# A change to a kernel

A Trainium2 kernel in raw Bass. Each change is traced through the code before it is run; then its result is given, and at the end why.

## The inputs

From the reference program:

~~~python
kernel_name = 'mk_adj_resnorm_d4_adj_r2_8a01af'
~~~

The reference program's inputs, by name, type and shape:

~~~text
x: float32 [128, 64, 256]
adj: int32 [64, 64]
L0_gnn_W_heads: float32 [4, 256, 256]
L0_gnn_a_heads: float32 [4, 512]
L0_gnn_W_out: float32 [1024, 256]
L0_gnn_a_out: float32 [512]
L0_gnn_w1: float32 [256, 256]
L0_gnn_b1: float32 [256]
L0_gnn_w2: float32 [256, 256]
L0_gnn_b2: float32 [256]
L0_gnn_ln_gamma: float32 [256]
L0_gnn_ln_beta: float32 [256]
L1_gnn_Wq: float32 [256, 256]
L1_gnn_bq: float32 [256]
L1_gnn_Wk: float32 [256, 256]
L1_gnn_bk: float32 [256]
L1_gnn_Wv: float32 [256, 256]
L1_gnn_bv: float32 [256]
L1_gnn_Wo: float32 [256, 256]
L1_gnn_bo: float32 [256]
L2_gnn_W: float32 [256, 512]
L2_gnn_b: float32 [256]
L3_gnn_W: float32 [256, 128]
L3_gnn_a: float32 [2, 128, 1]
~~~

## The kernel

This version passes the check below. Parts that the changes do not touch are left out, as marked.

~~~python
from contextlib import ExitStack
import concourse.bass as bass
from concourse import mybir
F32 = mybir.dt.float32
F32R = mybir.dt.float32r
F16 = mybir.dt.float16
I32 = mybir.dt.int32
ALU = mybir.AluOpType
ACT = mybir.ActivationFunctionType
AX_X = mybir.AxisListType.X
P = 128
NODES = 64
D = 256
C = D // P
T = 2
G = T * P
H0 = 4
H1 = 8
HC = 4
DH = D // H1
D3 = 128
BIG = -(2.0 ** 100)
EPS = 1e-5
MAGIC = float(0x5F3759DF)
ORDER = "FL" * 25
def take(first, later):
    at, done = {"F": 0, "L": 0}, {"F": 0, "L": 0}
    stream = {"F": first, "L": later}
    for k in ORDER:
        at[k] += 1
        while done[k] < at[k]:
            done[k] = next(stream[k], 99)
    assert min(done.values()) == 99, done
def alone(parts):
    for _ in parts:
        pass
class Banks:
    def __init__(self, tensor, full, free, uses):
        self.tensor, self.full, self.free, self.uses = tensor, full, free, uses
        self.n = len(full)
    def per_group(self, b):
        return (self.uses - b + self.n - 1) // self.n
    def bank(self, u):
        return self.tensor[:, u % self.n, :]
    def before(self, g, u):
        return g * self.per_group(u % self.n) + u // self.n + 1
    def acquire(self, pe, g, u):
        pe.wait_ge(self.free[u % self.n], self.before(g, u))
    def arrived(self, eng, g, u):
        eng.wait_ge(self.full[u % self.n], self.before(g, u))
    def evacuated(self, eng, g, u):
        eng.wait_ge(self.free[u % self.n], self.before(g, u) + 1)
    def filled(self, ins, u):
        ins.then_inc(self.full[u % self.n], 1)
    def release(self, ins, u):
        ins.then_inc(self.free[u % self.n], 1)
class Chain:
    def __init__(self, eng, sem, per_group):
        self.eng, self.sem, self.per_group = eng, sem, per_group
    def start(self, g):
        self.base, self.n = g * self.per_group, 0
    def add(self, ins):
        self.n += 1
        ins.then_inc(self.sem, 1)
    def link(self, ins):
        self.add(ins)
        self.eng.wait_ge(self.sem, self.base + self.n)
    def end(self):
        assert self.n == self.per_group, (self.n, self.per_group)
def build_program(nc, io):
    groups = io["x"].shape[0] // G
    with ExitStack() as ctx:
        def sb(name, shape, dt):
            return ctx.enter_context(nc.sbuf_tensor(name, shape, dt))
        def sem(name):
            return ctx.enter_context(nc.semaphore(name))
        def pair(name, shape):
            return sb(name + "_hi", shape, F32R), sb(name + "_lo", shape, F32R)
# ... lines 79 to 88 left out
        same = sb("same_graph", [P, P], F32R)
        mask0 = sb("mask0", [P, NODES], F32R)
        mask1 = sb("mask1", [P, NODES], F32)
# ... lines 92 to 108 left out
        at = [0]
        def w32(*shape):
            n = 1
            for s in shape:
                n *= s
            v = work[:, at[0]:at[0] + n]
            at[0] += n
            if len(shape) == 2:
                v = v.rearrange("p (a b) -> p a b", a=shape[0])
            if len(shape) == 3:
                v = v.rearrange("p (a b c) -> p a b c", a=shape[0], b=shape[1])
            return v
# ... lines 121 to 140 left out
        sc = w32(T * H1, NODES)
# ... lines 142 to 172 left out
        def rpair(name, shape):
            return sb(name + "_hi", shape, F32R), sb(name + "_lo", shape, F32R)
# ... lines 175 to 196 left out
        qt = rpair("qt", [P, C, G])
        kt = rpair("kt", [P, C, G])
        kd = rpair("k_diag", [P, C, T, HC, P])
# ... lines 200 to 206 left out
        dg3 = [kt[s][:, 0, 0:T * NODES] for s in range(2)]
        pt3 = [kt[s][:, 1, 0:T * P].rearrange("p (t n) -> p t n", t=T) for s in range(2)]
        pb3 = [pb1[s][:, 0, 0:T, :] for s in range(2)]
        psum_a = ctx.enter_context(nc.psum_tensor("psum_a", [P, 4, 512], F32))
        psum_b = ctx.enter_context(nc.psum_tensor("psum_b", [P, 4, 512], F32))
        A = Banks(psum_a, [sem(f"a_full{i}") for i in range(4)], [sem(f"a_free{i}") for i in range(4)], 19)
        B = Banks(psum_b, [sem(f"b_full{i}") for i in range(4)], [sem(f"b_free{i}") for i in range(4)], 26)
# ... lines 214 to 263 left out
        v_lo = sem("v_lo")
        kd_loaded = sem("kd_loaded")
        s_ready = sem("s_ready")
        s_exp = sem("s_exp")
# ... lines 268 to 285 left out
        out_rows = io["out"].rearrange("(g t p) n -> g p t n", t=T, p=P)
        def bc(v, shape):
            return v.broadcast_to(shape)
        def col(v):
            return v.rearrange("p (n a) -> p n a", a=1)
        def row(name):
            return io[name].rearrange("(a n) -> a n", a=1)
        def own_heads(eng, copy, g, n):
            t, c = n // C, n % C
            u = 9 + 2 * n
            B.arrived(eng, g, u)
            for h in range(HC):
                last = copy(ot1[32 * h:32 * h + 32, c, t * P:t * P + P], B.bank(u)[32 * h:32 * h + 32, h * P:h * P + P])
            B.release(last, u)
        RAW0, RAW1 = 6, 7
        block = ctx.enter_context(nc.Block())
        @block.sync
        def _(sp):
            def first(*pairs):
                for dst, src in pairs:
                    sp.dma_start(dst, src).then_inc(raw_loaded, 16)
            first((raw_wh, io["w_heads"].rearrange("h (c p) n -> p h c n", p=P)),
                  (raw_wo, io["w_out"].rearrange("(k p) n -> p k n", p=P)),
                  (raw_w3, io["w3"].rearrange("(c p) n -> p c n", p=P)),
                  (raw_a, io["a_heads"].rearrange("(a h) (k n) -> a h k n", a=1, k=2).broadcast_to([P, H0, 2, D])),
                  (raw_ao, io["a_out"].rearrange("(a k n) -> a k n", a=1, k=2).broadcast_to([P, 2, D])),
                  (raw_a3, io["a3"].rearrange("(a k) n -> a k n", a=1).broadcast_to([P, 2, D3])))
            sp.wait_ge(set_act, 6)
            sp.wait_ge(set_dve, 6)
            first((raw_wp[:, 0], io["wqT"].rearrange("(c p) n -> p c n", p=P)),
                  (raw_wp[:, 1], io["wkT"].rearrange("(c p) n -> p c n", p=P)),
                  (raw_wp[:, 2], io["wvT"].rearrange("(c p) n -> p c n", p=P)),
                  (raw_wp[:, 3], io["woT"].rearrange("(c p) n -> p c n", p=P)),
                  (raw_wf[:, 0], io["w1"].rearrange("(c p) n -> p c n", p=P)),
                  (raw_wf[:, 1], io["w2"].rearrange("(c p) n -> p c n", p=P)),
                  (raw_wm, io["wmT"].rearrange("(k c p) n -> p k c n", k=2, p=P)))
            sp.wait_ge(set_act, 9)
            sp.wait_ge(set_dve, 9)
            def rows(g, first=False):
                if not first:
                    sp.wait_ge(x_split, 5 * g)
                sp.dma_start(x_in, x_rows[g]).then_inc(x_loaded, 16)
                sp.dma_start(xt_in, x_cols[g]).then_inc(x_loaded, 16)
            def keys(g):
                for s in range(2):
                    if s == 0:
                        sp.wait_ge(k_hi, g + 1)
                    else:
                        B.evacuated(sp, g, 1)
                    for h in range(HC):
                        rows = slice(32 * h, 32 * h + 32)
                        sp.dma_start(kd[s][rows, :, :, h, :].bitcast(F32),
                                     kt[s][rows].rearrange("p c (t n) -> p c t n", t=T).bitcast(F32)).then_inc(kd_loaded, 16)
            def store(g):
                sp.wait_ge(res_ready, g + 1)
                sp.dma_start(out_rows[g], res).then_inc(stored, 16)
            sp.sem_inc(stored, 16)
            rows(0, first=True)
            rows(1)
            keys(0)
            with sp.Fori(0, groups - 2) as g:
                rows(g + 2)
                store(g)
                keys(g + 1)
            store(groups - 2)
            keys(groups - 1)
            store(groups - 1)
            sp.wait_ge(stored, 16 * groups + 16)
        @block.gpsimd
        def _(pool):
            po = nc.gpsimd
            for dst, src in ((b2_bc[:, :], row("b2").broadcast_to([P, D])),
                             (gamma_bc[:, :], row("gamma").broadcast_to([P, D])),
                             (beta_bc[:, :], row("beta").broadcast_to([P, D])),
                             (bo_bc[:, :], row("bo").broadcast_to([P, D])),
                             (degb_bc[:, :], row("bm").broadcast_to([P, D])),
                             (adj_i[0:NODES, :], io["adj"]), (adj_i[NODES:P, :], io["adj"]),
                             (adjt_i[0:NODES, :], io["adjT"]), (adjt_i[NODES:P, :], io["adjT"])):
                pool.dma_start(dst, src).then_inc(const_loaded, 16)
            for n, (dst, src) in enumerate(((b1c, "b1"), (bqc, "bq"), (bkc, "bk"), (bvc, "bv"))):
                pool.dma_start(dst[:, :], io[src]).then_inc(const_loaded, 16)
            po.memset(wide, 0.0).then_inc(pool_set, 1)
            po.memset(eye2[:, :], 0.0).then_inc(pool_set, 1)
            po.memset(same[:, :].bitcast(F32), 0.0).then_inc(pool_set, 1)
            po.memset(adj_t[:, :].bitcast(F32), 0.0).then_inc(pool_set, 1)
            for t in (*pb, *pb1, *kd):
                v = t[tuple([slice(None)] * len(t.shape))]
                po.memset(v.bitcast(F32) if t.dtype == F32R else v, 0.0).then_inc(pool_set, 1)
            pool.wait_ge(pool_set, 10)
            po.affine_select(out=wide, in_=wide, compare_op=ALU.not_equal, fill=1.0, base=0,
                             pattern=[[-1, P]], channel_multiplier=1).then_inc(pool_set, 1)
            po.affine_select(out=eye2[:, :], in_=eye2[:, :], compare_op=ALU.not_equal, fill=1.0, base=0,
                             pattern=[[-1, NODES]], channel_multiplier=1).then_inc(pool_set, 1)
            pool.wait_ge(pool_set, 12)
            po.affine_select(out=eye2[:, :], in_=eye2[:, :], compare_op=ALU.not_equal, fill=1.0, base=-NODES,
                             pattern=[[-1, NODES]], channel_multiplier=1).then_inc(pool_set, 1)
            po.memset(three_halves[:, :], 1.5).then_inc(pool_set, 1)
            po.tensor_copy(ident[:, :], wide).then_inc(pool_set, 1)
            po.tensor_copy(ident16[:, :], wide).then_inc(pool_set, 1)
            pool.wait_ge(pool_set, 16)
            pool.wait_ge(const_loaded, 16 * 13)
            pool.wait_ge(set_dve, 16)
            def newton(nr, variance, n_ready, steps, n0):
                v, q, y = nr[:, 0, :], nr[:, 1, :], nr[:, 3, :]
                pool.wait_ge(variance, n_ready)
                n = 0
                for _ in range(3):
                    for o, a, b, op in ((q, y, y, ALU.mult), (q, q, v, ALU.mult),
                                        (q, q, three_halves[:, 0:1].broadcast_to([P, T]), ALU.add), (y, y, q, ALU.mult)):
                        po.tensor_tensor(o, a, b, op).then_inc(steps, 1)
                        n += 1
                        if n < 12:
                            pool.wait_ge(steps, n0 + n)
            def l0(g, first=False):
                if not first:
                    pool.wait_ge(x1_ready, g)
                pool.wait_ge(x_loaded, 32 * g + 32)
                po.tensor_tensor(x_beta, x_in, bc(beta_bc[:, :].rearrange("p (a n) -> p a n", a=1), [P, T, D]),
                                 ALU.add).then_inc(x_split, 1)
                po.tensor_scalar(xt[0][:, :, :], xt_in, 1.0, None, ALU.mult).then_inc(x_split, 1)
# ... lines 406 to 411 left out
                for s, v in enumerate((fsm_hi, fsm_lo)):
                    po.tensor_tensor(dg[s].rearrange("p (a n) -> p a n", n=NODES),
                                     bc(col(v[:, :, :].bitcast(F32).rearrange("p t h -> p (t h)")), [P, T * H0, NODES]),
                                     bc(eye2[:, :].rearrange("p (a n) -> p a n", a=1), [P, T * H0, NODES]),
                                     ALU.mult).then_inc(diag_ready, 1)
                yield 1
                pool.wait_ge(row_max_ready, g + 1)
                po.tensor_tensor(lg, lg, bc(col(rmax[:, 0, :]), [P, T * H0, NODES]), ALU.subtract).then_inc(logits_ready, 1)
                yield 2
                pool.wait_ge(row_sum_ready, g + 1)
                po.tensor_tensor(pr, lg, bc(col(rden[:, 0, :]), [P, T * H0, NODES]), ALU.mult).then_inc(prob_ready, 1)
                yield 8
                for h in range(H0):
# ... lines 425 to 441 left out
            def l13(g):
                pool.wait_ge(x1_ready, g + 1)
                po.tensor_tensor(x1b, x1, bc(bo_bc[:, :].rearrange("p (a n) -> p a n", a=1), [P, T, D]),
                                 ALU.add).then_inc(x1b_ready, 1)
                yield 4
                pool.wait_ge(s_sum_ready, g + 1)
                po.tensor_tensor(sc, sc, bc(col(sden[:, 0, :]), [P, T * H1, NODES]), ALU.mult).then_inc(s_prob, 1)
                yield 11
                newton(nr1, b_variance, 3 * g + 1, b_newton, 36 * g)
                yield 12
                pool.wait_ge(x16_hi, 2 * g + 1)
                po.tensor_tensor(x16[:, 1], x2, x16[:, 0], ALU.subtract).then_inc(x16_lo, 1)
                po.tensor_tensor(x2b, x2, bc(degb_bc[:, :].rearrange("p (a n) -> p a n", a=1), [P, T, D]),
                                 ALU.add).then_inc(x1b_ready, 1)
                yield 15
# ... lines 457 to 461 left out
                newton(nr1, b_variance, 3 * g + 3, b_newton, 36 * g + 24)
            alone(l0(0, first=True))
            with pool.Fori(1, groups) as g:
                take(l0(g), l13(g - 1))
            alone(l13(groups - 1))
        @block.scalar
        def _(act):
# ... lines 469 to 482 left out
            def softmax_parts(eng, g, logits, ready, exp_done, n=1, scale=1.0):
                eng.wait_ge(ready, n * g + n)
                sc_.activation(logits, logits, ACT.Exp, scale=scale).then_inc(exp_done, 1)
            def high(g, src, dst, ready, done):
                act.wait_ge(ready, g + 1)
                sc_.activation(dst[0:NODES, :, 0:NODES], src[0:NODES], ACT.Copy).then_inc(done, 1)
                sc_.activation(dst[NODES:P, :, NODES:P], src[NODES:P], ACT.Copy).then_inc(done, 1)
# ... lines 490 to 507 left out
                def elu_exp(n, u):
                    A.arrived(act, g, u)
                    if n >= 2:
                        A.evacuated(act, g, 8 + n - 2)
                    sc_.activation(ex[n % 2], A.bank(u).rearrange("p (c n) -> p c n", c=C), ACT.Exp).then_inc(ex_ready, 1)
                def elu_high(n, u, dst):
                    A.evacuated(act, g, u)
                    sc_.activation(dst, hf[n % 2], ACT.Copy).then_inc(ht_hi, 1)
# ... lines 516 to 550 left out
            def cols(g, n, u):
                B.arrived(act, g, u)
                B.release(sc_.activation(xt1[:, :, :, :].rearrange("p s c n -> p (s c n)"),
                                         B.bank(u).bitcast(F16), ACT.Copy), u)
            def l13(g):
# ... lines 556 to 568 left out
                for q, (a, b) in enumerate(((0, NODES), (NODES, P))):
                    sc_.activation(pb1[0][a:b, :, :, a:b].rearrange("p t h n -> p (t h) n"), sc[a:b], ACT.Copy).then_inc(s_ph, 1)
                yield 6
                def turned(n):
                    B.arrived(act, g, 8 + 2 * n)
                    if n >= 2:
                        B.arrived(act, g, 9 + 2 * (n - 2))
                    B.release(sc_.activation(pt1[:, n % 2], B.bank(8 + 2 * n).bitcast(F16).rearrange("p (s n) -> p s n", s=2),
                                             ACT.Copy), 8 + 2 * n)
# ... lines 578 to 620 left out
        def _(dve):
# ... lines 622 to 655 left out
            ve.tensor_scalar(mask0[:, :], adj_f[:, :], 0.0, BIG, ALU.is_le, ALU.mult).then_inc(set_dve, 1)
            ve.tensor_scalar(mask1[:, :], adj_f[:, :], 0.0, BIG, ALU.is_equal, ALU.mult).then_inc(set_dve, 1)
            ve.tensor_copy(adj_t[0:NODES, 0:NODES], adjt_i[0:NODES, :]).then_inc(set_dve, 1)
            ve.tensor_copy(adj_t[NODES:P, NODES:P], adjt_i[NODES:P, :]).then_inc(set_dve, 1)
# ... lines 660 to 685 left out
            def norm_apply(src, dst, mv, nr, steps, n, add):
                dve.wait_ge(steps, n)
                for t in range(T):
                    add[t](ve.tensor_scalar(dst[:, t, :], src[:, t, :], mv[:, 0, t:t + 1], nr[:, 3, t:t + 1],
                                            ALU.subtract, ALU.mult))
            def leaky_max(ch, e, mx, slope, last=None):
                if slope is not None:
                    ch.link(ve.scalar_tensor_tensor(e, e, slope, e, ALU.mult, ALU.max))
                ins = ve.tensor_reduce(mx, e, AX_X, ALU.max)
                if last is None:
                    ch.link(ins)
                else:
                    ins.then_inc(last, 1)
            def soft_logits(ch, e, mx, slope, done):
                leaky_max(ch, e, mx, slope)
                ve.tensor_tensor(e, e, bc(col(mx), list(e.shape)), ALU.subtract).then_inc(done, 1)
            def inverse_sum(ch, e, dn, ok=False, last=None):
                ch.link(ve.tensor_reduce(dn, e, AX_X, ALU.add))
                if ok:
                    ch.link(ve.tensor_scalar(dn, dn, row_ok[:, 0:1], None, ALU.mult))
                ins = ve.reciprocal(dn, dn)
                if last is None:
                    ch.link(ins)
                else:
                    ins.then_inc(last, 1)
            def soft_probs(ch, e, pr_, dn, done):
                inverse_sum(ch, e, dn)
                ve.tensor_tensor(pr_, e, bc(col(dn), list(e.shape)), ALU.mult).then_inc(done, 1)
            def low(pr_, hi, lo, done):
                for a, b in ((0, NODES), (NODES, P)):
                    ve.tensor_tensor(lo[a:b, :, a:b], pr_[a:b], hi[a:b, :, a:b], ALU.subtract).then_inc(done, 1)
            def l0(g):
                ch = ca
                ca.start(g)
                A.arrived(dve, g, 0)
                A.release(ve.tensor_copy(f_raw, A.bank(0)[:, 0:16 * T].rearrange("p (t n) -> p t n", t=T)), 0)
                A.evacuated(dve, g, 0)
                ch.link(ve.tensor_tensor(f_sum, f_raw[:, :, 0:8], f_raw[:, :, 8:16], ALU.add))
                ch.link(ve.tensor_copy(fsm_hi[:, :, :], f_sum[:, :, H0:2 * H0]))
                ve.tensor_tensor(fsm_lo[:, :, :], f_sum[:, :, H0:2 * H0], fsm_hi[:, :, :].bitcast(F32),
                                 ALU.subtract).then_inc(scores_ready, 1)
                yield 1
                A.arrived(dve, g, 1)
                for t in range(T):
                    last = ve.tensor_tensor(lg[:, t * H0:(t + 1) * H0, :],
                                            A.bank(1)[:, t * H0 * NODES:(t + 1) * H0 * NODES].rearrange("p (h n) -> p h n", h=H0),
                                            bc(col(f_sum[:, t, 0:H0]), [P, H0, NODES]), ALU.add)
                    if t < T - 1:
                        ch.add(last)
                A.release(last, 1)
                A.evacuated(dve, g, 1)
                leaky_max(ch, lg, rmax[:, 0, :], 0.01, row_max_ready)
                yield 2
# ... lines 739 to 745 left out
                for t in range(T):
                    for c in range(C):
                        u = 4 + C * t + c
                        dve.wait_ge(zt_hi, 4 * g + C * t + c + 1)
                        A.release(ve.tensor_tensor(zt[1][:, c, :, t * P:t * P + P],
                                                   A.bank(u).rearrange("p (h n) -> p h n", h=H0),
                                                   zt[0][:, c, :, t * P:t * P + P].bitcast(F32), ALU.subtract), u)
                    yield 6 + t
                def elu(n, u):
                    dve.wait_ge(ex_ready, 5 * g + n + 1)
                    ch.link(ve.tensor_scalar(ex[n % 2], ex[n % 2], 1.0, -1.0, ALU.min, ALU.add))
                    if n >= 2:
                        dve.wait_ge(ht_lo, 5 * g + n - 1)
                    A.release(ve.scalar_tensor_tensor(hf[n % 2], A.bank(u).rearrange("p (c n) -> p c n", c=C), 0.0,
                                                      ex[n % 2], ALU.max, ALU.add), u)
                for h in range(H0):
                    elu(h, 8 + h)
                    yield 8 + h
                for t in range(T):
                    dve.wait_ge(wh2_hi, T * g + t + 1)
                    ch.add(ve.tensor_copy(g2[:, t, :], A.bank(12 + t)[:, D:D + 2]))
                    A.release(ve.tensor_tensor(wh2[1][:, t, :], A.bank(12 + t)[:, 0:D + 2],
                                               wh2[0][:, t, :].bitcast(F32), ALU.subtract), 12 + t)
                    yield 12 + t
                A.evacuated(dve, g, 13)
                ch.link(ve.tensor_copy(fsm_hi[:, 0, 0:T], g2[:, :, 1]))
                ch.link(ve.tensor_tensor(fsm_lo[:, 0, 0:T], g2[:, :, 1], fsm_hi[:, 0, 0:T].bitcast(F32), ALU.subtract))
                for s, v in enumerate((fsm_hi, fsm_lo)):
                    ve.tensor_tensor(dg2[s].rearrange("p (a n) -> p a n", n=NODES),
                                     bc(col(v[:, 0, 0:T].bitcast(F32)), [P, T, NODES]),
                                     bc(eye2[:, :].rearrange("p (a n) -> p a n", a=1), [P, T, NODES]),
                                     ALU.mult).then_inc(diag2_ready, 1)
                e2 = lg[:, 0:T, :]
                A.arrived(dve, g, 14)
                A.release(ve.tensor_tensor(e2, A.bank(14)[:, 0:T * NODES].rearrange("p (t n) -> p t n", t=T),
                                           bc(g2[:, :, 0:1], [P, T, NODES]), ALU.add), 14)
                A.evacuated(dve, g, 14)
                soft_logits(ch, e2, rmax[:, 0, 0:T], 0.01, logits2_ready)
                yield 14
                dve.wait_ge(exp2_ready, g + 1)
                soft_probs(ch, e2, pr[:, 0:T, :], rden[:, 0, 0:T], prob2_ready)
                yield 15
                dve.wait_ge(prob2_ready, g + 1)
                dve.wait_ge(ph2_ready, 2 * g + 2)
                low(pr[:, 0:T, :], pb2[0], pb2[1], pl2_ready)
                yield 18
                elu(4, 16)
                yield 20
                A.arrived(dve, g, 18)
                A.release(ve.tensor_tensor(y0, A.bank(18).rearrange("p (t n) -> p t n", t=T),
                                           bc(b2_bc[:, :].rearrange("p (a n) -> p a n", a=1), [P, T, D]), ALU.add), 18)
                A.evacuated(dve, g, 18)
                norm_stats(ch, y0, st0, mv0, nr0, a_variance)
                yield 22
                norm_apply(y0, z0, mv0, nr0, a_newton, 24 * g + 12, [ch.add, ch.link])
                ch.link(ve.tensor_tensor(z0, z0, bc(gamma_bc[:, :].rearrange("p (a n) -> p a n", a=1), [P, T, D]), ALU.mult))
                ch.link(ve.tensor_tensor(z0, z0, x_beta, ALU.add))
                norm_stats(ch, z0, st0, mv0, nr0, a_variance)
                yield 24
                norm_apply(z0, x1, mv0, nr0, a_newton, 24 * g + 24, [ch.add, lambda i: i.then_inc(x1_ready, 1)])
                ca.end()
            def l13(g):
                ch = cb
                cb.start(g)
                for u, dst, bias, hi in ((1, kt, bkc, k_hi), (2, qt, bqc, q_hi)):
                    dve.wait_ge(hi, g + 1)
                    for c in range(C):
                        last = ve.scalar_tensor_tensor(dst[1][:, c, :], B.bank(u)[:, c * G:(c + 1) * G], bias[:, c:c + 1],
                                                       dst[0][:, c, :].bitcast(F32), ALU.add, ALU.subtract)
                    B.release(last, u)
                dve.wait_ge(v_hi, g + 1)
                B.release(ve.tensor_tensor(vv[1][:, :, :], B.bank(3).rearrange("p (t n) -> p t n", t=T),
                                           vv[0][:, :, :].bitcast(F32), ALU.subtract), 3)
                yield 1
                for t in range(T):
                    for c in range(C):
                        u = 4 + C * t + c
                        B.arrived(dve, g, u)
                        s4 = B.bank(u).rearrange("p (h n) -> p h n", h=HC)
                        for a, b in ((0, NODES), (NODES, P)):
                            k0 = t * H1 + c * HC
                            last = ve.tensor_tensor(sc[a:b, k0:k0 + HC, :], s4[a:b, :, a:b],
                                                    bc(mask1[a:b, :].rearrange("p (a n) -> p a n", a=1), [NODES, HC, NODES]),
                                                    ALU.add)
                            if a == 0:
                                ch.add(last)
                        B.release(last, u)
                    yield 2 + t
                for u in range(4, 8):
                    B.evacuated(dve, g, u)
                soft_logits(ch, sc, smax[:, 0, :], None, s_ready)
                yield 4
                dve.wait_ge(s_exp, g + 1)
                inverse_sum(ch, sc, sden[:, 0, :], ok=True, last=s_sum_ready)
                yield 5
                dve.wait_ge(s_prob, g + 1)
                dve.wait_ge(s_ph, 2 * g + 2)
                for a, b in ((0, NODES), (NODES, P)):
                    ve.tensor_tensor(pb1[1][a:b, :, :, a:b].rearrange("p t h n -> p (t h) n"), sc[a:b],
                                     pb1[0][a:b, :, :, a:b].rearrange("p t h n -> p (t h) n"), ALU.subtract).then_inc(s_pl, 1)
                yield 6
                for n in range(T * C):
                    if n % C:
                        own_heads(dve, ve.tensor_copy, g, n)
                    yield 7 + n
                dve.wait_ge(o_hi, g + 1)
                for c in range(C):
                    last = ve.scalar_tensor_tensor(o1[1][:, c, :], ot1[:, c, :], bvc[:, c:c + 1],
                                                   o1[0][:, c, :].bitcast(F32), ALU.add, ALU.subtract)
                last.then_inc(o_lo, 1)
                dve.wait_ge(x1b_ready, 2 * g + 1)
                B.arrived(dve, g, 16)
                B.release(ve.tensor_tensor(y1, B.bank(16).rearrange("p (t n) -> p t n", t=T), x1b, ALU.add), 16)
                B.evacuated(dve, g, 16)
                norm_stats(ch, y1, st1, mv1, nr1, b_variance)
                yield 12
                norm_apply(y1, x2, mv1, nr1, b_newton, 36 * g + 12, [ch.add, lambda i: i.then_inc(xs_ready, 1)])
                yield 13
                dve.wait_ge(mj_hi, g + 1)
                B.release(ve.tensor_tensor(mj[1], B.bank(19).rearrange("p (t n) -> p t n", t=T),
                                           mj[0].bitcast(F32), ALU.subtract), 19)
                yield 14
                B.arrived(dve, g, 20)
                B.evacuated(dve, g, 18)
                B.release(ve.tensor_tensor(y1, B.bank(20).rearrange("p (t n) -> p t n", t=T), t1, ALU.add), 20)
                B.evacuated(dve, g, 20)
                dve.wait_ge(x1b_ready, 2 * g + 2)
                ch.link(ve.tensor_tensor(y1, y1, x2b, ALU.add))
                norm_stats(ch, y1, st1, mv1, nr1, b_variance)
                yield 16
                norm_apply(y1, x3, mv1, nr1, b_newton, 36 * g + 24, [ch.add, lambda i: i.then_inc(xs_ready, 1)])
                yield 17
                B.arrived(dve, g, 22)
                B.release(ve.tensor_copy(h3, B.bank(22)[:, 0:T * (D3 + 2)].rearrange("p (t n) -> p t n", t=T)), 22)
                B.evacuated(dve, g, 22)
                ch.link(ve.tensor_copy(fsm3_hi[:, :], h3[:, :, D3 + 1]))
                ch.link(ve.tensor_tensor(fsm3_lo[:, :], h3[:, :, D3 + 1], fsm3_hi[:, :].bitcast(F32), ALU.subtract))
                for s, v in enumerate((fsm3_hi, fsm3_lo)):
                    ve.tensor_tensor(dg3[s].rearrange("p (a n) -> p a n", n=NODES), bc(col(v[:, :].bitcast(F32)), [P, T, NODES]),
                                     bc(eye2[:, :].rearrange("p (a n) -> p a n", a=1), [P, T, NODES]),
                                     ALU.mult).then_inc(diag3_ready, 1)
                dve.wait_ge(h3_hi, g + 1)
                ch.link(ve.tensor_tensor(h3r[1], h3[:, :, 0:D3], h3r[0].bitcast(F32), ALU.subtract))
                yield 18
                B.arrived(dve, g, 23)
                B.release(ve.tensor_tensor(lg3, B.bank(23)[:, 0:T * NODES].rearrange("p (t n) -> p t n", t=T),
                                           bc(h3[:, :, D3:D3 + 1], [P, T, NODES]), ALU.add), 23)
                B.evacuated(dve, g, 23)
                soft_logits(ch, lg3, m3[:, 0, :], 0.2, logits3_ready)
                yield 19
# ... lines 896 to 902 left out
                ch.add(ve.tensor_tensor(y1[:, :, D3:D], h3[:, :, 0:D3], x3[:, :, D3:D], ALU.add))
                B.arrived(dve, g, 25)
                B.release(ve.tensor_tensor(y1[:, :, 0:D3], B.bank(25)[:, 0:T * D3].rearrange("p (t n) -> p t n", t=T),
                                           x3[:, :, 0:D3], ALU.add), 25)
                B.evacuated(dve, g, 25)
                norm_stats(ch, y1, st1, mv1, nr1, b_variance)
                yield 24
# ... lines 910 to 912 left out
            alone(l0(0))
            with dve.Fori(1, groups) as g:
                take(l0(g), l13(g - 1))
            alone(l13(groups - 1))
        @block.tensor
        def _(pe):
            te = nc.tensor
            def mm3(out, lhs, rhs, start, stop):
                te.matmul(out, lhs[0], rhs[0], start=start, stop=False)
                te.matmul(out, lhs[0], rhs[1], start=False, stop=False)
                return te.matmul(out, lhs[1], rhs[0], start=False, stop=stop)
            pe.wait_ge(set_dve, 16)
            pe.wait_ge(pool_set, 16)
            def l0(g):
                pe.wait_ge(x_split, 5 * g + 3)
                A.acquire(pe, g, 0)
                for t in range(T):
                    o = A.bank(0)[:, 16 * t:16 * t + 16]
                    cs = slice(t * P, t * P + P)
                    for c in range(C):
                        if c == C - 1:
                            for k in range(C):
                                te.matmul(o[:, 0:8], xt[1][:, k, cs], wa[:, k, 0, :], start=False, stop=False)
                        last = te.matmul(o, xt[0][:, c, cs], wa[:, c, :, :].rearrange("p s n -> p (s n)"),
                                         start=(c == 0), stop=(c == C - 1))
                A.filled(last, 0)
                yield 1
                pe.wait_ge(diag_ready, 2 * g + 2)
                A.acquire(pe, g, 1)
                te.matmul(A.bank(1), same[:, :], dg[0], start=True, stop=False)
                te.matmul(A.bank(1), same[:, :], dg[1], start=False, stop=False)
                A.filled(te.matmul(A.bank(1).rearrange("p (a n) -> p a n", n=NODES), ident[:, :],
                                   bc(mask0[:, :].rearrange("p (a n) -> p a n", a=1), [P, T * H0, NODES]),
                                   start=False, stop=True), 1)
                yield 4
                pe.wait_ge(ph_ready, 2 * g + 2)
                pe.wait_ge(pl_ready, 2 * g + 2)
                for t in range(T):
                    A.acquire(pe, g, 2 + t)
                    o = A.bank(2 + t).bitcast(F16)
                    for s in range(2):
                        for h in range(H0):
                            k = (s * H0 + h) * P
                            last = te.transpose(o[:, k:k + P], pb[s][:, t * H0 + h, :], ident16[:, :])
                    A.filled(last, 2 + t)
                yield 5
                pe.wait_ge(x_split, 5 * g + 5)
                for t in range(T):
                    A.evacuated(pe, g, 2 + t)
                    for c in range(C):
                        u = 4 + C * t + c
                        A.acquire(pe, g, u)
                        A.filled(mm3(A.bank(u), [xn[s][:, t, c * P:c * P + P] for s in range(2)],
                                     [pt0[:, s, t, :] for s in range(2)], True, True), u)
                    yield 6 + t
                for u in range(4, 8):
                    A.evacuated(pe, g, u)
                for h in range(H0):
                    u = 8 + h
                    A.acquire(pe, g, u)
                    for oc in range(C):
                        for c in range(C):
                            last = mm3(A.bank(u)[:, oc * G:oc * G + G],
                                       [wh[s][:, h, c, oc * P:oc * P + P] for s in range(2)],
                                       [zt[s][:, c, h, :] for s in range(2)], c == 0, c == C - 1)
                    A.filled(last, u)
                    yield 8 + h
                for t in range(T):
                    u = 12 + t
                    A.acquire(pe, g, u)
                    for k in range(H0 * C):
                        if t == 0 and k % C == 0:
                            pe.wait_ge(ht_lo, 5 * g + k // C + 1)
                        last = mm3(A.bank(u)[:, 0:D + 2], [ht[s][:, k, t * P:t * P + P] for s in range(2)],
                                   [wo[s][:, k, :] for s in range(2)], k == 0, k == H0 * C - 1)
                    A.filled(last, u)
                    yield 12 + t
                pe.wait_ge(diag2_ready, 2 * g + 2)
                A.acquire(pe, g, 14)
                o = A.bank(14)[:, 0:T * NODES]
                te.matmul(o, same[:, :], dg2[0], start=True, stop=False)
                te.matmul(o, same[:, :], dg2[1], start=False, stop=False)
                A.filled(te.matmul(o.rearrange("p (a n) -> p a n", n=NODES), ident[:, :],
                                   bc(mask0[:, :].rearrange("p (a n) -> p a n", a=1), [P, T, NODES]),
                                   start=False, stop=True), 14)
                yield 16
                pe.wait_ge(ph2_ready, 2 * g + 2)
                pe.wait_ge(pl2_ready, 2 * g + 2)
                A.acquire(pe, g, 15)
                o = A.bank(15).bitcast(F16)
                for s in range(2):
                    for t in range(T):
                        k = (s * T + t) * P
                        last = te.transpose(o[:, k:k + P], pb2[s][:, t, :], ident16[:, :])
                A.filled(last, 15)
                yield 17
                A.evacuated(pe, g, 15)
                A.evacuated(pe, g, 13)
                A.acquire(pe, g, 16)
                for c in range(C):
                    for t in range(T):
                        k = c * G + t * P
                        last = mm3(A.bank(16)[:, k:k + P], [wh2[s][:, t, c * P:c * P + P] for s in range(2)],
                                   [pt2[s][:, t, :] for s in range(2)], True, True)
                A.filled(last, 16)
                yield 19
                pe.wait_ge(ht_lo, 5 * g + 5)
                A.acquire(pe, g, 17)
                for oc in range(C):
                    for c in range(C):
                        last = mm3(A.bank(17)[:, oc * G:oc * G + G], [wf[s][:, 0, c, oc * P:oc * P + P] for s in range(2)],
                                   [ott[s][:, c, :] for s in range(2)], c == 0, c == C - 1)
                A.filled(last, 17)
                yield 20
                pe.wait_ge(hid_lo, g + 1)
                A.acquire(pe, g, 18)
                for t in range(T):
                    o = A.bank(18)[:, t * D:t * D + D]
                    cs = slice(t * P, t * P + P)
                    for c in range(C):
                        if c == C - 1:
                            for k in range(C):
                                for s in range(2):
                                    te.matmul(o[:, k * P:k * P + P], ott[s][:, k, cs], ident[:, :], start=False, stop=False)
                        last = mm3(o, [hdt[s][:, c, cs] for s in range(2)], [wf[s][:, 1, c, :] for s in range(2)],
                                   c == 0, c == C - 1)
                A.filled(last, 18)
            def cols(g, n, u):
                if n == 0:
                    pe.wait_ge(x1_16hi, g + 1)
                    pe.wait_ge(x1_16lo, g + 1)
                else:
                    pe.wait_ge(x16_hi, 2 * g + n)
                    pe.wait_ge(x16_lo, 2 * g + n)
                src = x16a if n == 0 else x16
                B.acquire(pe, g, u)
                o = B.bank(u).bitcast(F16)
                for s in range(2):
                    for c in range(C):
                        for t in range(T):
                            k = (s * C + c) * G + t * P
                            last = te.transpose(o[:, k:k + P], src[:, s, t, c * P:c * P + P], ident16[:, :])
                B.filled(last, u)
                B.evacuated(pe, g, u)
            def rows(u, w, n, t0=0):
                for t in range(T):
                    for c in range(C):
                        last = mm3(B.bank(u)[:, t * n:t * n + n], [xt1[:, s, c, t * P:t * P + P] for s in range(2)],
                                   [w[s][:, c, :] for s in range(2)], c == 0, c == C - 1)
                B.filled(last, u)
            def l13(g):
                cols(g, 0, 0)
                for u, m in ((1, 1), (2, 0)):
                    B.acquire(pe, g, u)
                    for oc in range(C):
                        for c in range(C):
                            last = mm3(B.bank(u)[:, oc * G:oc * G + G], [wp[s][:, m, c, oc * P:oc * P + P] for s in range(2)],
                                       [xt1[:, s, c, :] for s in range(2)], c == 0, c == C - 1)
                    B.filled(last, u)
                B.acquire(pe, g, 3)
                rows(3, [wp[s][:, 2] for s in range(2)], D)
                yield 1
                B.evacuated(pe, g, 2)
                pe.wait_ge(kd_loaded, 128 * g + 128)
                for t in range(T):
                    for c in range(C):
                        u = 4 + C * t + c
                        B.acquire(pe, g, u)
                        B.filled(mm3(B.bank(u), [qt[s][:, c, t * P:t * P + P] for s in range(2)],
                                     [kd[s][:, c, t, :, :].rearrange("p h n -> p (h n)") for s in range(2)], True, True), u)
                    yield 2 + t
                yield 6
                pe.wait_ge(s_ph, 2 * g + 2)
                pe.wait_ge(s_pl, 2 * g + 2)
                def turn(n):
                    t, c = n // C, n % C
                    u = 8 + 2 * n
                    B.acquire(pe, g, u)
                    o = B.bank(u).bitcast(F16)
                    for s in range(2):
                        for h in range(HC):
                            k = (s * HC + h) * P
                            last = te.transpose(o[:, k:k + P], pb1[s][:, t, c * HC + h, :], ident16[:, :])
                    B.filled(last, u)
                def values(n):
                    t, c = n // C, n % C
                    u = 9 + 2 * n
                    B.acquire(pe, g, u)
                    B.evacuated(pe, g, u - 1)
                    B.filled(mm3(B.bank(u), [vv[s][:, t, c * P:c * P + P] for s in range(2)],
                                 [pt1[:, n % 2, s, :] for s in range(2)], True, True), u)
                turn(0)
                for n in range(T * C):
                    if n + 1 < T * C:
                        turn(n + 1)
                    values(n)
                    yield 7 + n
                pe.wait_ge(o_lo, g + 1)
                B.acquire(pe, g, 16)
                for t in range(T):
                    for c in range(C):
                        last = mm3(B.bank(16)[:, t * D:t * D + D], [o1[s][:, c, t * P:t * P + P] for s in range(2)],
                                   [wp[s][:, 3, c, :] for s in range(2)], c == 0, c == C - 1)
                B.filled(last, 16)
                yield 13
                cols(g, 1, 17)
                B.acquire(pe, g, 18)
                rows(18, [wm[s][:, 0] for s in range(2)], D)
                B.acquire(pe, g, 19)
                rows(19, [wm[s][:, 1] for s in range(2)], D)
                yield 14
                B.evacuated(pe, g, 19)
                B.acquire(pe, g, 20)
                for s in range(2):
                    last = te.matmul(B.bank(20), adj_t[:, :], mj[s].rearrange("p t n -> p (t n)"), start=(s == 0), stop=(s == 1))
                B.filled(last, 20)
                yield 17
                cols(g, 2, 21)
                B.acquire(pe, g, 22)
                rows(22, [w3[s][:, :, :] for s in range(2)], D3 + 2)
                yield 18
                pe.wait_ge(diag3_ready, 2 * g + 2)
                B.acquire(pe, g, 23)
                o = B.bank(23)[:, 0:T * NODES]
                te.matmul(o, same[:, :], dg3[0], start=True, stop=False)
                te.matmul(o, same[:, :], dg3[1], start=False, stop=False)
                B.filled(te.matmul(o.rearrange("p (a n) -> p a n", n=NODES), ident[:, :],
                                   bc(mask0[:, :].rearrange("p (a n) -> p a n", a=1), [P, T, NODES]),
                                   start=False, stop=True), 23)
                yield 21
                pe.wait_ge(ph3_ready, 2 * g + 2)
                pe.wait_ge(pl3_ready, 2 * g + 2)
                B.acquire(pe, g, 24)
                o = B.bank(24).bitcast(F16)
                for s in range(2):
                    for t in range(T):
                        k = (s * T + t) * P
                        last = te.transpose(o[:, k:k + P], pb3[s][:, t, :], ident16[:, :])
                B.filled(last, 24)
                yield 22
                B.evacuated(pe, g, 24)
                B.acquire(pe, g, 25)
                for t in range(T):
                    last = mm3(B.bank(25)[:, t * D3:t * D3 + D3], [pt3[s][:, t, :] for s in range(2)],
                               [h3r[s][:, t, :] for s in range(2)], True, True)
                B.filled(last, 25)
            alone(l0(0))
            with pe.Fori(1, groups) as g:
                take(l0(g), l13(g - 1))
            alone(l13(groups - 1))
def kernel(x, adj, L0_gnn_W_heads, L0_gnn_a_heads, L0_gnn_W_out, L0_gnn_a_out, L0_gnn_w1, L0_gnn_b1, L0_gnn_w2,
           L0_gnn_b2, L0_gnn_ln_gamma, L0_gnn_ln_beta, L1_gnn_Wq, L1_gnn_bq, L1_gnn_Wk, L1_gnn_bk, L1_gnn_Wv,
# ... lines 1165 to 1169 left out
    def lay(a):
        return _np.ascontiguousarray(a)
    def cols(b):
        return lay(_np.reshape(b, (2, 128)).T)
# ... lines 1174 to 1185 left out
    io = {n: nc.dram_tensor(n + "_dram", a.shape, _mybir.dt.from_np(a.dtype), kind="ExternalInput").ap()
          for n, a in arrays.items()}
    io["out"] = nc.dram_tensor("out_dram", rows.shape, _mybir.dt.float32, kind="ExternalOutput").ap()
# ... lines 1189 to 1192 left out
~~~

## The check

Each version is built for the chip and then run in the instruction-level simulator with its race detector on. The run must end, and the outputs must be finite and agree with the reference within bounds. A version can fail by a data race, a semaphore race, a deadlock, NaN or inf, wrong values, a read of memory that it has not written, or a refusal by the build. The simulator fills memory that was never written with NaN and refuses most reads of bytes that still belong to an earlier tile.

## Change 1, to the kernel above

~~~diff
--- before.py
+++ after.py
@@ -1073,13 +1073,15 @@
                 rows(3, [wp[s][:, 2] for s in range(2)], D)
                 yield 1
                 B.evacuated(pe, g, 2)
-                pe.wait_ge(kd_loaded, 128 * g + 128)
                 for t in range(T):
                     for c in range(C):
                         u = 4 + C * t + c
                         B.acquire(pe, g, u)
-                        B.filled(mm3(B.bank(u), [qt[s][:, c, t * P:t * P + P] for s in range(2)],
-                                     [kd[s][:, c, t, :, :].rearrange("p h n -> p (h n)") for s in range(2)], True, True), u)
+                        for h in range(HC):
+                            part = slice(32 * h, 32 * h + 32)
+                            last = mm3(B.bank(u)[:, h * P:h * P + P], [qt[s][part, c, t * P:t * P + P] for s in range(2)],
+                                       [kt[s][part, c, t * P:t * P + P] for s in range(2)], True, True)
+                        B.filled(last, u)
                     yield 2 + t
                 yield 6
                 pe.wait_ge(s_ph, 2 * g + 2)
~~~

### Trace

1. The diff has one hunk, in the tensor engine's `l13`.
   - It removes `pe.wait_ge(kd_loaded, 128 * g + 128)`.
   - For banks u = 4..7 it replaces one `mm3` over all 128 partitions of `qt` and `kd` by four `mm3` per bank. Head h uses partitions 32h..32h+31 of `qt` and `kt`, and writes columns h*128..h*128+127 of bank u. One `B.filled(last, u)` follows.
   - `keys(g)` on the sync engine is outside the hunk and unchanged.

2. Arithmetic. `kd[s][rows, :, :, h, :]` received head h's 32 rows of `kt` and zeros elsewhere. Column block h of the old product was therefore a contraction over rows 32h..32h+31 only. The new product has the same terms, and the output is 128 partitions by 4*128 = 512 fp32, one 2 KiB bank. The values agree.

3. Does `start=True` in head 1 spoil head 0? Each `mm3` runs start, add, add before the next head starts. The Trainium skill's PSUM page says the start flag clears written bits and not data, over the whole bank. Head 0 is complete when head 1 clears the bits, and nobody adds to columns 0..127 again. This closes.

4. Is `kt` ready without the removed wait? The remaining wait is `B.evacuated(pe, g, 2)`. Bank 2 has (26-2+3)//4 = 6 uses per group, so the threshold is 6g+2: 2 at g=0, 8 at g=1.
   - The vector engine handles (1, kt) first and (2, qt) second, after `dve.wait_ge(hi, g + 1)` with k_hi and then q_hi.
   - The release of bank 2 comes from an instruction behind both `kt[1]` writes on a FIFO engine, and the k_hi wait covers `kt[0]`.
   - The new read of `kt` is ordered after its writers.

5. Do later writes of `kt` wait for the new matmul reads? `dg3` is `kt[s][:, 0, 0:128]` and is written by the vector engine after `B.arrived(dve, g, u)` for u = 4..7. Those fills follow the matmuls, which complete in program order. This pair closes.

6. The removed wait had a second function. Who else reads `kt`? `keys(g)` still issues, for s in 0..1 and h in 0..3, `sp.dma_start(kd[s][rows, ...], kt[s][rows]...)` with `then_inc(kd_loaded, 16)`: 8 transfers, 128 counts per group.
   - Before: transfers finish, `kd_loaded` reaches 128g+128, the tensor engine passes, fills bank 4, the vector engine sees `B.arrived` and later writes `dg3`.
   - After: no printed line waits on `kd_loaded`. The sync engine waits on k_hi, `B.evacuated(sp, g, 1)`, `x_split`, `res_ready` and finally `stored`; none of these counts these transfers.

7. Group 0 by hand. `keys(0)` with s=1, h=3 reads `kt[1][96:128]`, both chunks, all 256 columns. The vector engine later writes `dg3[1]`, which covers `kt[1][:, 0, 0:128]`, including partitions 96..127. Its path is bank 4..7 fills, softmax, norms, bank 22, then the multiply into `dg3`. Nothing in the printed path follows from the transfer's completion. Read and write of the same bytes are unordered. The time between them is long, but distance is not an order.

8. Last trip. At g=groups - 1, `keys(groups - 1)` writes the same `kd` blocks as `keys(groups - 2)`. The sync engine's wait `k_hi >= groups` no longer implies that `kd_loaded` reached 128 * (groups - 1). The Trainium skill's DMA page says that placing two transfers on one queue or engine does not order them. This last pair is a second unordered pair, write against write. The final `sp.wait_ge(stored, 16 * groups + 16)` counts the stores and the first `sp.sem_inc(stored, 16)`, not these transfers.

9. Could left-out lines restore the edge? Parts of the scalar engine's `l13` and of `kernel` are left out. The printed `dg3` write has no such wait in front of it, and nothing is assumed about unseen lines.

10. The four heads start at partitions 0, 32, 64 and 96, so they occupy four row tiles and all target bank u. The PSUM page says different row tiles may not access one bank at the same time and that software must synchronise them. No wait stands between head 0 and head 1, so this is a bank conflict on the chip; whether the simulator models it is not shown. Start 96 is a legal tile position by the TensorE page, though a builder's own limit could refuse it.

11. Weighing: values and the new matmul reads are sound. The surviving transfers, however, lost their only printed completion wait, so their read of `kt` is unordered with the `dg3` write on every schedule. The row tiles sharing a bank point to the same class. A refusal of the partition-96 operand is the lesser possibility. The forecast is a data race.

Verdict before the run: it fails with a data race (chance of passing: 13 in 100).

### Result

The version failed with a data race.

~~~text
PsumBankConflict: PSUM bank conflict (core 0): PE WRITE(psum_b) and the earlier PE WRITE(psum_b) both use PSUM bank 4, partitions 0-31, and nothing orders them: the earlier instruction is PE instruction #244 and engine PE is only synchronized with PE instructions through #226. PSUM collision: two Tensor Engine matmuls from different row tiles (stationary operands at SBUF partitions 0 and 32, tiling mode 32x128) write the same PSUM bank quadrant (partitions 0-127 and 0-127) without ordering. The PE array runs different row tiles of one tiling mode concurrently; on trn2 this is NRT error 1004 (PSUM_COLLISION) at 4 or more fp32 columns per matmul and silently wrong sums at 1-2 columns.
Prior Instruction I-2225 :  PE Matmult out=[dt.float32@psum_b_set:[[2048, 128], [1, 128]]] in=[dt.float32r@kt_hi_set:[[512, 32], [1, 128]], dt.float32r@qt_lo_set:[[512, 32], [1, 128]]] start_tensor_calc=False stop_tensor_calc=True tile_size=(32, 128) tile_position=(0, 0) 
Current Instruction I-2226 :  PE Matmult out=[dt.float32@psum_b_set+128:[[2048, 128], [1, 128]]] in=[dt.float32r@kt_hi_set+16384:[[512, 32], [1, 128]], dt.float32r@qt_hi_set+16384:[[512, 32], [1, 128]]] start_tensor_calc=True stop_tensor_calc=False tile_size=(32, 128) tile_position=(32, 0) 
~~~

## Trying a fix

Step 10 found this: I-2225 is head 0's last matmul at tile_position=(0, 0), I-2226 is head 1's first at (32, 0), 128 columns on, both in bank 4. Each row tile needs its own bank. The unordered transfers of steps 6 to 8 also need a later `kd_loaded` wait.

~~~diff
--- before.py
+++ after.py
@@ -824,6 +824,6 @@
                         s4 = B.bank(u).rearrange("p (h n) -> p h n", h=HC)
                         for a, b in ((0, NODES), (NODES, P)):
-                            k0 = t * H1 + c * HC
-                            last = ve.tensor_tensor(sc[a:b, k0:k0 + HC, :], s4[a:b, :, a:b],
+                            heads = sc[a:b].rearrange("p (n h) m -> p n h m", h=HC)
+                            last = ve.tensor_tensor(heads[:, :, u - 4, :], s4[a:b, :, a:b],
                                                     bc(mask1[a:b, :].rearrange("p (a n) -> p a n", a=1), [NODES, HC, NODES]),
                                                     ALU.add)
@@ -1078,11 +1078,14 @@
                         u = 4 + C * t + c
                         B.acquire(pe, g, u)
-                        for h in range(HC):
-                            part = slice(32 * h, 32 * h + 32)
-                            last = mm3(B.bank(u)[:, h * P:h * P + P], [qt[s][part, c, t * P:t * P + P] for s in range(2)],
-                                       [kt[s][part, c, t * P:t * P + P] for s in range(2)], True, True)
+                        h = u - 4
+                        part = slice(32 * h, 32 * h + 32)
+                        for n in range(T * C):
+                            k, m = n // C * P, n % C
+                            last = mm3(B.bank(u)[:, n * P:n * P + P], [qt[s][part, m, k:k + P] for s in range(2)],
+                                       [kt[s][part, m, k:k + P] for s in range(2)], True, True)
                         B.filled(last, u)
                     yield 2 + t
                 yield 6
+                pe.wait_ge(kd_loaded, 128 * g + 128)
                 pe.wait_ge(s_ph, 2 * g + 2)
                 pe.wait_ge(s_pl, 2 * g + 2)
~~~

Use u of `B` now takes only row tile u - 4, with its four (t, c) blocks in 512 columns; `sc` index 4n + h restores the old order. Fill, release and chain counts stay. The later `kd_loaded` wait orders the transfers before `dg3` and the next group without holding up the scores. Risks are the strided 4-D view of `sc`, and a left-out line that reuses `kt` before the moved wait. Both look small. Chance of passing: 84 in 100.

The patched version passed the check.

The run confirms that one bank per row tile clears the reported conflict; the patched version was not run on a chip. "Each row tile needs its own bank" is too strong: a wait between heads would also order them. The patch cures the fault. The moved `kd_loaded` wait was not tested alone, and it still holds `turn(0)` for eight copies per group into `kd` that no printed line reads. If no left-out line reads `kd`, the `keys` calls could go with it.

## Why change 1 failed

The rule comes from the message and from the PSUM page of the Trainium skill: two matmuls from different row tiles of one tiling mode may not write one bank quadrant at once, and software must order them. Disjoint columns do not help.

In the earlier kernel `kd`, with zeros outside each head's rows, let one 128-partition `mm3` serve all heads, so only one row tile wrote the bank.

A chip would be harmed: at 128 columns the message gives error 1004.

The trace in hindsight. The forecast was right, but step 11 rested mainly on the `keys` transfers. The reported pair is the row-tile conflict of step 10, which was ranked second.

Step 3 is false: "runs start, add, add before the next head starts". Different row tiles run concurrently, and nothing makes head 1's first matmul wait until head 0's last add has finished.

The result settles step 10's doubt, since the checker models row tiles. The patched version keeps the same `part` slices, up to partition 96, so step 11's possible refusal falls away.

Steps 6 to 9, on `kd_loaded`, `dg3` and the last trip's repeated `kd` writes, follow from printed lines with some omitted. No run reported that fault. The patched version keeps the transfers and orders them by the later `kd_loaded` wait, so its pass does not show what they would do without one.

To carry over. When a matmul is split along its contraction partitions into row tiles of one tiling mode, such as 32-row slices, check that slices starting at different partitions do not write the same PSUM bank and quadrant without a wait or an explicit drain between them, even in disjoint columns.
